# A change to a kernel

A Trainium2 kernel in raw Bass. Each change is traced through the code before it is run; then its result is given, and at the end why.

## The inputs

From the reference program:

~~~python
kernel_name = 'mk_flamingo_gated_d2_seqx_r4_e5d1b3'
~~~

The reference program's inputs, by name, type and shape:

~~~text
x: float32 [8, 100, 256]
ctx_768: float32 [8, 361, 192]
g_xattn: float32 [2]
g_ffn: float32 [2]
L0_xattn_Wq: float32 [256, 256]
L0_xattn_bq: float32 [256]
L0_xattn_Wk: float32 [192, 256]
L0_xattn_bk: float32 [256]
L0_xattn_Wv: float32 [192, 256]
L0_xattn_bv: float32 [256]
L0_xattn_W1: float32 [256, 512]
L0_xattn_b1: float32 [512]
L0_xattn_W2: float32 [512, 256]
L0_xattn_b2: float32 [256]
L0_ffn_w_router: float32 [256, 8]
L0_ffn_w1: float32 [8, 256, 1024]
L0_ffn_b1: float32 [8, 1024]
L0_ffn_w2: float32 [8, 1024, 256]
L0_ffn_b2: float32 [8, 256]
L1_xattn_W_d2v: float32 [256, 192]
L1_xattn_b_d2v: float32 [256]
L1_xattn_W_img: float32 [256, 256]
L1_xattn_b_img: float32 [256]
L1_xattn_W_txt: float32 [256, 256]
L1_xattn_b_txt: float32 [256]
L1_xattn_W_att0: float32 [128, 256]
L1_xattn_b_att0: float32 [128]
L1_xattn_W_att1: float32 [128, 256]
L1_xattn_b_att1: float32 [128]
L1_xattn_W_f1: float32 [1024, 512]
L1_xattn_b_f1: float32 [1024]
L1_xattn_W_f2: float32 [256, 1024]
L1_xattn_b_f2: float32 [256]
L1_ffn_sim_matrix: float32 [256, 16]
L1_ffn_gates: float32 [16]
L1_ffn_q_proj: float32 [16, 256, 128]
L1_ffn_k_proj: float32 [16, 256, 128]
L1_ffn_v_proj: float32 [16, 256, 128]
L1_ffn_o_proj: float32 [16, 128, 256]
~~~

## The kernel

This version passes the check below. Parts that the changes do not touch are left out, as marked.

~~~python
from contextlib import ExitStack
import concourse.bass as bass
import numpy as np
from concourse import mybir
ALU = mybir.AluOpType
ACT = mybir.ActivationFunctionType
AX = mybir.AxisListType
F32 = mybir.dt.float32
BF16 = mybir.dt.bfloat16
I32 = mybir.dt.int32
U32 = mybir.dt.uint32
RMAX = bass.bass_isa.ReduceOp.max
RADD = bass.bass_isa.ReduceOp.add
P = 128
B, N, D = 8, 100, 256
T = B * N
HT = T // 2
M, DT = 361, 192
KC = DT // 2
H, HD = 16, 16
CH = [(0, 121), (121, 121), (242, 119)]
CW = 121
F0 = 512
E0, FE = 8, 1024
KF = FE // P
SLOTS = P
OVER = T // SLOTS
TILES = E0 + OVER
E1, HE = 16, 128
BIT_F = 1024
STAGE = 14004
VW = HD + 1
UNITS = 13
OWN = (0, 3, 6)
MAGIC = 12582912.0
EPS = 1e-5
BIG = 1e30
CONST = {}
# ... lines 39 to 43 left out
CONST_W = _at
COLS = {"bq": 0, "bk": 2, "b1": 4, "d2v": 8, "img": 10, "att": 12, "txt": 14, "f1": 16, "bv": 24}
COLS_W = 28
ROWS = {"bv": (0, 256), "b2": (256, 512), "att": (512, 768), "f2": (768, 1024),
        "gates": (1024, 1040), "gx": (1040, 1042), "gf": (1042, 1044)}
ROWS_W = 1044
TERN = {}
# ... lines 51 to 55 left out
TERN_W = _at
TERN_NAMES = list(TERN)
RAW = {}
# ... lines 59 to 62 left out
def shape_constants():
    c = np.zeros((P, CONST_W), np.float32)
    def put(name, value):
        a, b = CONST[name]
        c[:, a:b][:value.shape[0]] = value
# ... lines 68 to 73 left out
    put("lower", np.tile((e[None, :] < e[:, None]).astype(np.float32).reshape(1, -1), (P, 1)))
    put("bounds", np.tile(np.arange(1, OVER + 1, dtype=np.float32) * SLOTS, (P, 1)))
    put("base", np.tile(e.astype(np.float32) * SLOTS, (P, 1)))
    put("rev8", np.tile((E0 - e).astype(np.float32), (P, 1)))
    put("rev16", np.tile((E1 - np.arange(E1)).astype(np.float32), (P, 1)))
    put("over", np.tile(np.arange(OVER, dtype=np.float32), (P, 1)))
    return c
def flamingo(nc, d):
    ctx = ExitStack()
    with ctx:
        def sb(name, shape, dt=F32):
            return ctx.enter_context(nc.sbuf_tensor(name, shape, dt))
        def sem(name):
            return ctx.enter_context(nc.semaphore(name))
# ... lines 88 to 99 left out
        kvt_region = sb("kvt", [P, 3 * B * 2 * P])
        kvt = kvt_region[0:CW, :].rearrange("p (c b a n) -> p c b a n", c=3, b=B, a=2)
        avg = sb("avg", [P, 2, B])
        w_a = sb("w_a", [P, 1552])
# ... lines 104 to 108 left out
        banks = ctx.enter_context(nc.psum_tensor("bank", [P, 8, 512], F32))
        psum = [banks[:, i, :] for i in range(8)]
        def const(name, n=P):
            a, b = CONST[name]
            return consts[0:n, a:b]
        ident = const("ident")
        def raw(name):
            p, w, _ = TERN[name]
            return stage[0:p, RAW[name]:RAW[name] + w]
        def weight(name):
            p, w, at = TERN[name]
            return tern[0:p, at:at + w]
        ctx_a = region[:, 0:5776].rearrange("p (k b m) -> p k b m", k=2, b=B)
        qa = region[:, 5776:8664].bitcast(BF16).rearrange("p (k b m) -> p k b m", k=2, b=B)
        qb = region[:, 8664:11552].bitcast(BF16).rearrange("p (k b m) -> p k b m", k=2, b=B)
        kvT_cols = kvT[:, :, :, :].rearrange("p k b m -> p (k b m)")
        kT = kvt_region[:, 0:2 * B * M].rearrange("p (k b m) -> p k b m", k=2, b=B)
        v_all = stage[0:CW, STAGE - 3 * B * H * VW:].rearrange("p (r c h w) -> p r c h w", r=B, c=3, h=H)
        v_b = [v_all[:, B - 1 - b] for b in range(B)]
        xT_cols = xT[:, :, :].rearrange("p k t -> p (k t)")
        qm = [xT_cols[:, u * 8 * N:(u + 1) * 8 * N].rearrange("p (t j n) -> p t j n", t=2, j=4) for u in range(2)]
        probsT = [cols_of[0:CW, a:a + 12 * 4 * N].rearrange("p (c i n) -> p c i n", c=3, i=4)
                  for cols_of, a in ((region, 5776), (kvT_cols, 0))]
        nmT = [kvT_cols[:, 5200 + 200 * u:5400 + 200 * u].bitcast(BF16) for u in range(2)]
        zo = kvT_cols[:, 4800:5200]
        at = [0]
        def cut(n):
            at[0] += n
            return stage[:, at[0] - n:at[0]]
        qT = xn_region[:, 0:2 * T].rearrange("p (k t) -> p k t", k=2)
        h0T = stage[:, 9000:9000 + 4 * T].rearrange("p (m t) -> p m t", m=4)
        w_q = w_a[:, 0:512].rearrange("p (k n) -> p k n", k=2)
        w_k = w_a[0:KC, 512:1024].rearrange("p (k n) -> p k n", k=2)
        w_v = w_a[0:KC, 1024:1536].rearrange("p (k n) -> p k n", k=2)
# ... lines 143 to 148 left out
        at[0] = 6144
# ... lines 150 to 152 left out
        xsT = [cut(D).rearrange("p (k s) -> p k s", k=2) for _ in range(2)]
        hsT = [cut(KF * SLOTS).rearrange("p (m s) -> p m s", m=KF) for _ in range(2)]
        ys = [cut(D) for _ in range(2)]
        y_tok = cut(B * D)[0:N].rearrange("p (b n) -> p b n", b=B)
        at[0] = 0
# ... lines 158 to 160 left out
        bprobs = [cut(M)[0:N] for _ in range(3)]
        bprobsT = [cut(3 * N)[0:CW] for _ in range(2)]
        qavg = cut(B).bitcast(BF16).rearrange("p (k b) -> p k b", k=2)
        q_tmp = cut(2 * T)
        h1T = region[:, 0:8 * T].rearrange("p (m t) -> p m t", m=8)
        q1T = region[:, 8 * T:8 * T + 4 * T].bitcast(BF16).rearrange("p (m t) -> p m t", m=8)
        at[0] = 0
# ... lines 168 to 173 left out
        def cut_r(n):
            at_r[0] += n
            return region[:, at_r[0] - n:at_r[0]]
# ... lines 177 to 189 left out
        nmax = sb("nmax", [N, 2, H])
        nres = sb("nres", [N, H])
        recip = sb("recip", [N, H])
        ones_bf = sb("ones_bf", [P, CW], BF16)
        ident_bf = sb("ident_bf", [N, N], BF16)
        psums = sb("psums", [N, B, H])
# ... lines 196 to 217 left out
        sig = sb("sig", [N, E1])
        nsq = sb("nsq", [N, B])
        zero_tile = sb("zero_tile", [P, D])
        S = {n: sem(n) for n in (
            "small_in", "x_in", "raw_in", "ctx_half_in0", "ctx_half_in1", "ffn_in", "w_abs", "w_abs_all", "tern_ready",
            "ln_var", "ln_std", "ln_out", "ln_turned", "xT_ready",
            "max_part", "max_all", "quantised", "layer_mm", "layer_out", "kv_mm", "kv_out",
            "q_mm", "q_out",
            "pv_mm", "o_out",
            "h0_mm", "h0_out", "y0_mm", "x1_done",
            "logit_mm", "logit_a", "logit_e", "onehot_done", "rank_mm", "slot_done", "te_done", "zeroed",
            "scattered", "w1_in0", "w1_in1", "w2_in0", "w2_in1", "xs_in0", "xs_in1", "xs_turned", "xs_out",
            "h_mm", "h_out_a", "h_out_v", "y_mm", "y_out", "y_stored0", "y_stored1", "y_free", "gathered0", "gathered1", "gathered2", "gathered3", "x2_done",
            "txt_mm", "txt_out", "fsum_done", "bs_mm", "bmax", "bexp", "bnorm", "bturned", "bturn_out",
            "bpv_mm", "f_done", "f1_mm", "f1_out", "q1_done", "f2_mm", "h1_scale", "h1_scaled", "x3_done",
            "sq_done", "simsq_done", "simn_mm", "lg_mm", "lg_act", "lg_vec", "w_done", "wT_mm", "wT_out",
            "wT_stored", "w0_mm", "p_in0", "p_in1", "wb_in0", "wb_in1", "xw_done", "qkv_mm", "qkv_out",
            "vt_mm", "vt_out", "ls_mm", "lmax", "lexp", "lnorm", "lturned", "lturn_out", "lpv_mm", "o_ready",
            "o_in0", "o_in1", "wz_in0", "wz_in1", "z_done", "out_mm", "yT_out", "y_turned", "x4_done",
            "out_stored", "dve_step", "act_step", "gates_done", "unit_max", "thresholds", "pool_step", "below_done", "large_in", "large_abs", "zero_tile_set",
            "w_kv_in", "ctx_mm", "ctx_out", "v_ones", "qm_done", "x_mm", "x_max", "nm_done", "y_mm_a", "y_out_a", "zo_out",
            "t_mm", "on_done", "f_mm", "txt_ready", "consts_bf", "w1_small_in")}
        block = ctx.enter_context(nc.Block())
        def add_out(dve, a, b):
            dve.wait_ge(S["bpv_mm"], B * a + b + 1)
            dst = fT[:, :, b * N:(b + 1) * N]
            dve.scalar_tensor_tensor(dst, psum[5 + b % 2][:, None, 0:N].to_broadcast([P, 2, N]), 0.1, dst,
                                     ALU.mult, ALU.add).then_inc(S["f_done"], 1)
        @block.sync
        def _(sp):
# ... lines 248 to 265 left out
            def load_expert(u, e):
                sp.dma_start(e_w1[u], d["e_w1"][e]).then_inc(S[f"w1_in{u}"], 16)
            def load_expert_2(u, e):
                sp.dma_start(e_w2[u], d["e_w2"][e]).then_inc(S[f"w2_in{u}"], 16)
            def load_bias(u, e):
                sp.dma_start(e_b1[u], d["e_b1"][e]).then_inc(S[f"w2_in{u}"], 16)
                sp.dma_start(e_b2[u], d["e_b2"][bass.ds(e, 1), :].to_broadcast([P, D])).then_inc(S[f"w2_in{u}"], 16)
            sp.wait_ge(S["quantised"], 3)
            for u in range(2):
# ... lines 275 to 279 left out
            def reload(u, t, e):
                sp.wait_ge(S["h_mm"], t * 2 - 2)
                load_expert(u, e)
                sp.wait_ge(S["y_mm"], t - 1)
                load_expert_2(u, e)
                sp.wait_ge(S["y_out"], t + 1)
                load_bias(u, e)
            with sp.Fori(1, E0 // 2) as i:
# ... lines 288 to 294 left out
            def load_weights(u, e):
                sp.dma_start(w_bc[u], d["w_dram"][bass.ds(e, 1), :].to_broadcast([P, T])).then_inc(S[f"wb_in{u}"], 16)
            def load_proj(u, e):
                sp.dma_start(p_w[u], d["p_qkv"][e]).then_inc(S[f"p_in{u}"], 16)
# ... lines 299 to 311 left out
            def load_out(u, e):
                sp.dma_start(w_bc[u], d["w_dram"][bass.ds(e, 1), :].to_broadcast([P, T])).then_inc(S[f"wz_in{u}"], 16)
            def load_out_w(u, e):
                sp.dma_start(o_w[u], d["p_o"][e]).then_inc(S[f"o_in{u}"], 16)
# ... lines 316 to 323 left out
                    sp.wait_ge(S["out_mm"], i * 2 + (u + 1))
                    load_out_w(u, i * 2 + u)
            for b in range(B):
                sp.wait_ge(S["x4_done"], b + 1)
                sp.dma_start(d["out"][b], x[:, b, :]).then_inc(S["out_stored"], 16)
            sp.wait_ge(S["out_stored"], 16 * B)
        @block.gpsimd
        def _(pool):
            def reduce_all(n, col, op):
                pool.wait_ge(S["max_part"], n)
                pool.partition_all_reduce(scol[:, col + 1:col + 2], scol[:, col:col + 1], P, op)\
                    .then_inc(S["max_all"], 1)
            pool.sem_inc(S["y_free"], 2)
            pool.memset(zero_tile[:, :], 0.0).then_inc(S["zero_tile_set"], 1)
            reduce_all(1, 0, RMAX)
            pool.wait_ge(S["w_abs"], 1)
            pool.partition_all_reduce(wabs[:, 7:12], wabs[:, 0:5], P, RADD).then_inc(S["w_abs_all"], 1)
            def below(name):
                i, p = TERN_NAMES.index(name), TERN[name][0]
                return pool.tensor_scalar(weight(name), raw(name), ws[0:p, 1, i:i + 1], None, ALU.is_lt)
            def spread_q(b):
                if b >= 2:
                    pool.wait_ge(S["y_mm_a"], UNITS * (b - 1))
                pool.tensor_tensor(qm[b % 2], qT[:, :, None, b * N:(b + 1) * N].to_broadcast([P, 2, 4, N]),
                                   const("quadmask")[:, None, :, None].to_broadcast([P, 2, 4, N]),
                                   ALU.mult).then_inc(S["qm_done"], 1)
# ... lines 350 to 369 left out
            pool.wait_ge(S["zero_tile_set"], 1)
            for t in range(TILES + 2):
                pool.dma_start(d["x_slots"][t * SLOTS:(t + 1) * SLOTS, :], zero_tile[:, :])\
                    .then_inc(S["zeroed"], 16)
            pool.wait_ge(S["zeroed"], 16 * (TILES + 2))
            pool.wait_ge(S["slot_done"], 1)
            for b in range(B):
                pool.indirect_dma_start(out=d["x_slots"], out_offset=bass.IndirectOffsetOnAxis(
                    ap=slot_of[:, b:b + 1], axis=0), in_=xn[:, b, :], in_offset=None).then_inc(S["scattered"], 16)
            pool.wait_ge(S["scattered"], 16 * B)
            def load_tile(u, t):
                pool.dma_start(xs[u], d["x_slots"][bass.ds(t * SLOTS, SLOTS), :]).then_inc(S[f"xs_in{u}"], 16)
            load_tile(0, 0)
            load_tile(1, 1)
            with pool.Fori(0, TILES // 2) as i:
                for u in range(2):
                    t = i * 2 + u
                    pool.wait_ge(S["xs_turned"], i * 2 + (u + 1))
                    load_tile(u, i * 2 + (u + 2))
                    pool.wait_ge(S["y_out"], i * 2 + (u + 3))
                    pool.dma_start(d["y_slots"][bass.ds(t * SLOTS, SLOTS), :], ys[u])\
                        .then_inc(S[f"y_stored{u}"], 16)
                    pool.wait_ge(S[f"y_stored{u}"], i * 16 + 16)
                    pool.sem_inc(S["y_free"], 1)
            for u in range(2):
                pool.wait_ge(S[f"xs_in{u}"], 16 * (TILES // 2 + 1))
            for b in range(B):
                pool.indirect_dma_start(out=y_tok[:, b, :], out_offset=None, in_=d["y_slots"],
                                        in_offset=bass.IndirectOffsetOnAxis(ap=slot_of[:, b:b + 1], axis=0))\
                    .then_inc(S[f"gathered{b // 2}"], 16)
            reduce_all(4, 12, RMAX)
            reduce_all(5, 16, RMAX)
            reduce_all(6, 20, RMAX)
        @block.vector
        def _(dve):
            steps = [0]
            def link(ins):
                steps[0] += 1
                ins.then_inc(S["dve_step"], 1)
                dve.wait_ge(S["dve_step"], steps[0])
            def token_stats(b):
                return dve.bn_stats(stats[:, b, :], x[:, b, :])
            def layernorm(k, last_stats):
                link(last_stats)
                for b in range(B):
                    ins = dve.bn_aggr(mv[:, b, :], stats[:, b, :])
                link(ins)
                dve.tensor_scalar(var[:, :], mv[:, :, 1], EPS, None, ALU.add).then_inc(S["ln_var"], 1)
                dve.wait_ge(S["ln_std"], k)
                link(dve.reciprocal(rstd[:, :], std[:, :]))
                for b in range(B):
                    dve.tensor_scalar(xn[:, b, :], x[:, b, :], mv[:, b, 0:1], rstd[:, b:b + 1],
                                      ALU.subtract, ALU.mult).then_inc(S["ln_out"], 1)
            def scale_of(n, col, w):
                dve.wait_ge(S["max_all"], n)
                link(dve.tensor_scalar(scol[:, col + 2:col + 3], scol[:, col + 1:col + 2], 1e-8, 1.0 / 127.0,
                                       ALU.max, ALU.mult))
                link(dve.reciprocal(scol[:, col + 3:col + 4], scol[:, col + 2:col + 3]))
                a = TERN_NAMES.index(w[0])
                link(dve.tensor_scalar(scol[:, 40 + a:40 + a + len(w)], ws[:, 0, a:a + len(w)],
                                       scol[:, col + 2:col + 3], None, ALU.mult))
            def quantise(out, src, tmp, col, p=P):
                link(dve.tensor_scalar(tmp, src, scol[0:p, col + 3:col + 4], MAGIC, ALU.mult, ALU.add))
                return dve.tensor_scalar(out, tmp, MAGIC, None, ALU.subtract)
            dve.sem_inc(S["kv_out"], 6)
            dve.sem_inc(S["h_out_v"], 8)
            dve.sem_inc(S["y_out"], 2)
# ... lines 437 to 440 left out
            def ctx_maximum(h):
                dve.wait_ge(S[f"ctx_half_in{h}"], 16)
                return dve.tensor_reduce(umax[0:KC, h:h + 1], ctx_a[0:KC, :, 4 * h:4 * h + 4], AX.XYZ, ALU.max,
                                         apply_absolute_value=True)
# ... lines 445 to 458 left out
            def thresholds(a, b):
                for i, name in list(enumerate(TERN_NAMES))[a:b]:
                    p, w, _ = TERN[name]
                    ins = dve.tensor_scalar(ws[:, 0, i:i + 1], wabs[:, 7 + i:8 + i], 1.0 / (p * w), 1e-5,
                                            ALU.mult, ALU.max)
                link(ins)
                dve.tensor_scalar(ws[:, 1, a:b], ws[:, 0, a:b], -0.5, None, ALU.mult)
                link(dve.tensor_scalar(wabs[:, a:b], ws[:, 0, a:b], 0.5, None, ALU.mult))
            dve.wait_ge(S["w_abs_all"], 1)
            thresholds(0, 5)
            def above(name):
                i, p = TERN_NAMES.index(name), TERN[name][0]
                dve.scalar_tensor_tensor(weight(name), raw(name), wabs[0:p, i:i + 1],
                                         weight(name), ALU.is_gt, ALU.subtract).then_inc(S["tern_ready"], 1)
            def ternarise(*names):
                for name in names:
                    i, p = TERN_NAMES.index(name), TERN[name][0]
                    link(dve.tensor_scalar(weight(name), raw(name), ws[0:p, 1, i:i + 1], None,
                                           ALU.is_lt))
                    above(name)
# ... lines 479 to 483 left out
            def layer_maxima(stage_n, dst, col):
                with dve.Fori(0, B // 2) as i:
                    for u in range(2):
                        for m in range(2):
                            dve.wait_ge(S["layer_out"], i * 4 + (16 * stage_n + 2 * u + m + 5))
                            dve.tensor_reduce(umax[:, bass.ds(i * 4 + (2 * u + m), 1)],
                                              dst[:, m, i * 2 + u, :], AX.X, ALU.max, apply_absolute_value=True)\
                                .then_inc(S["unit_max"], 1)
                dve.wait_ge(S["unit_max"], 16 * (stage_n + 1))
                dve.tensor_reduce(scol[:, col:col + 1], umax[:, :], AX.X, ALU.max).then_inc(S["max_part"], 1)
            scale_of(1, 0, ("d2v",))
            quantise(qa[0:KC], ctx_a[0:KC], kvT[0:KC, :, :, :], 0, KC).then_inc(S["quantised"], 1)
            layer_maxima(0, kvT, 4)
            scale_of(2, 4, ("img",))
            quantise(qb, kvT[:, :, :, :], kvT[:, :, :, :], 4).then_inc(S["quantised"], 1)
            dve.wait_ge(S["w_abs_all"], 2)
            thresholds(5, 7)
            dve.sem_inc(S["thresholds"], 1)
            def score_maxima(b, w):
                for h in range(2):
                    dve.wait_ge(S["x_mm"], 2 * (4 * b + w) + h + 1)
                    dve.tensor_reduce(nmax[:, b % 2, 4 * w + 2 * h:4 * w + 2 * h + 2],
                                      banks[0:N, 2 * h:2 * h + 2, 0:M], AX.X, ALU.max, negate=True)\
                        .then_inc(S["x_max"], 1)
            def split_maxima(b):
                dve.wait_ge(S["x_max"], 8 * (b + 1))
                nm = nmax[:, b % 2, :].rearrange("p (w i) -> p w i", w=4)
                res = nres[:, :].rearrange("p (w i) -> p w i", w=4)
                hi, mid, lo = (nm3[:, b % 2, :, :, z] for z in range(3))
                link(dve.tensor_copy(hi, nm))
                link(dve.tensor_tensor(res, nm, hi, ALU.subtract))
                link(dve.tensor_copy(mid, res))
                dve.tensor_tensor(lo, res, mid, ALU.subtract).then_inc(S["nm_done"], 1)
            def normalise(b):
                dve.wait_ge(S["t_mm"], b + 1)
                sums = psum[7][0:N, :].rearrange("p (h w) -> p h w", h=H)
                link(dve.reciprocal(recip[:, :], sums[:, :, HD]))
                dve.tensor_tensor(tmp256[:, 0, :].rearrange("p (h w) -> p h w", h=H), sums[:, :, 0:HD],
                                  recip[:, :, None].to_broadcast([N, H, HD]), ALU.mult).then_inc(S["on_done"], 1)
# ... lines 523 to 550 left out
            def over_e(t, n=E0):
                return t[:, :, None].to_broadcast([N, B, n])
            def along_b(row, n=E0):
                return row[:, None, :].to_broadcast([N, B, n])
# ... lines 555 to 580 left out
            dve.tensor_scalar(tile_expert[0:1, :], te[0:1, :], float(E0 - 1), None, ALU.min)\
                .then_inc(S["te_done"], 1)
            link(dve.tensor_scalar(extra[:, :], extra_base[:, :], float(E0 - 1), float(SLOTS), ALU.add, ALU.mult))
            dve.tensor_tensor(rank[:, :, :], rank[:, :, :], onehot[:, :, :], ALU.mult)
            dve.tensor_tensor(l_b[:, :, 0:E0], onehot[:, :, :], along_b(const("base", N)), ALU.mult)
# ... lines 586 to 589 left out
            link(dve.tensor_tensor(r_c[:, :], r_c[:, :], r_b[:, :], ALU.subtract))
            link(dve.scalar_tensor_tensor(r_c[:, :], r_a[:, :], float(SLOTS), r_c[:, :], ALU.is_ge, ALU.mult))
            link(dve.tensor_tensor(r_b[:, :], r_b[:, :], r_a[:, :], ALU.add))
            dve.tensor_tensor(slot_of[:, :], r_b[:, :], r_c[:, :], ALU.add).then_inc(S["slot_done"], 1)
# ... lines 594 to 600 left out
            with dve.Fori(0, B) as b:
                for c, (_, rows_c) in enumerate(CH):
                    dve.wait_ge(S["kv_mm"], b * 3 + (c + 1))
                    for a in range(2):
                        dve.scalar_tensor_tensor(
                            kvt[0:rows_c, c, b, a, :], psum[c][0:rows_c, a * P:(a + 1) * P],
                            scol[0:rows_c, 43 + a:44 + a],
                            rows[0:rows_c, 512 + a * P:512 + (a + 1) * P], ALU.mult, ALU.add)\
                            .then_inc(S["kv_out"], 1)
            with dve.Fori(0, TILES // 2) as i:
                for u in range(2):
                    dve.wait_ge(S["h_mm"], i * 4 + (2 * u + 2))
                    dve.wait_ge(S[f"w2_in{u}"], i * 48 + 48)
                    for m in range(4, 8):
                        dve.tensor_scalar(hsT[u][:, m, :], psum[2 * u + 1][:, (m - 4) * P:(m - 3) * P],
                                          e_b1[u][:, m:m + 1], 0.0, ALU.add, ALU.max).then_inc(S["h_out_v"], 1)
                    dve.wait_ge(S["y_mm"], i * 2 + (u + 1))
                    dve.wait_ge(S["y_free"], i * 2 + (u + 1))
                    dve.tensor_tensor(ys[u], psum[4 + u][:, 0:D], e_b2[u], ALU.add).then_inc(S["y_out"], 1)
            for b in range(B + 1):
                if b < B:
                    dve.wait_ge(S[f"gathered{b // 2}"], 32)
                    dve.scalar_tensor_tensor(x[:, b, :], y_tok[:, b, :], top_w[:, b:b + 1], x[:, b, :],
                                             ALU.mult, ALU.add).then_inc(S["x2_done"], 1)
                if b >= 1:
                    dve.wait_ge(S["x2_done"], b)
                    ins = token_stats(b - 1)
            layernorm(3, ins)
            dve.wait_ge(S["xT_ready"], 12)
            dve.tensor_reduce(scol[:, 12:13], xT[:, :, :], AX.XY, ALU.max, apply_absolute_value=True)\
                .then_inc(S["max_part"], 1)
            scale_of(4, 12, ("txt",))
            quantise(qx.rearrange("p k t -> p (k t)"), xT[:, :, :].rearrange("p k t -> p (k t)"), q_tmp, 12)\
                .then_inc(S["quantised"], 1)
            for a in range(2):
# ... lines 636 to 641 left out
                for n in range(B + 4):
                    if n < B:
                        dve.wait_ge(S["bs_mm"], B * a + n + 1)
                        dve.tensor_reduce(nmax[:, 0, n:n + 1], psum[(B * a + n) % 3][0:N, 0:M], AX.X, ALU.max,
                                          negate=True).then_inc(S["bmax"], 1)
                    if 1 <= n <= B:
                        b = n - 1
# ... lines 649 to 705 left out
            def pick(src, out):
                link(dve.tensor_reduce(r_b[:, :], src[:, :, :], AX.X, ALU.max))
                link(dve.tensor_tensor(l_c[:, :, :], src[:, :, :], over_e(r_b, E1), ALU.is_equal))
                link(dve.tensor_tensor(l_c[:, :, :], l_c[:, :, :], along_b(const("rev16", N), E1), ALU.mult))
                link(dve.tensor_reduce(r_b[:, :], l_c[:, :, :], AX.X, ALU.max))
                link(dve.tensor_tensor(out[:, :, :], l_c[:, :, :], over_e(r_b, E1), ALU.is_equal))
# ... lines 712 to 744 left out
            for n in range(B + 2):
                if n < B:
                    dve.wait_ge(S["ls_mm"], n + 1)
                    dve.tensor_reduce(nmax[:, 0, n:n + 1], psum[n % 3][0:N, 0:N], AX.X, ALU.max, negate=True)\
                        .then_inc(S["lmax"], 1)
                if 1 <= n <= B:
# ... lines 751 to 767 left out
                    dve.tensor_tensor(z_w[u], oT, w_bc[u], ALU.mult).then_inc(S["z_done"], 1)
            for b in range(B):
                dve.wait_ge(S["y_turned"], b + 1)
                dve.scalar_tensor_tensor(x[:, b, :], psum[4 + b % 4][0:N, 0:D], tg[0:N, 3:4], x[:, b, :],
                                         ALU.mult, ALU.add).then_inc(S["x4_done"], 1)
        @block.scalar
        def _(act):
            act.dma_start(x[:, :, :], d["x"].rearrange("b n d -> n b d")).then_inc(S["x_in"], 16)
            for name in TERN_NAMES[:5]:
                act.dma_start(raw(name), d["t_" + name]).then_inc(S["raw_in"], 16)
            act.sem_inc(S["layer_out"], 4)
            act.sem_inc(S["h_out_a"], 8)
            def layernorm(k):
                act.wait_ge(S["ln_var"], k)
                act.activation(std[:, :], var[:, :], ACT.Sqrt).then_inc(S["ln_std"], 1)
                for n in range(4):
                    kk, half = n // 2, n % 2
                    act.wait_ge(S["ln_turned"], 4 * (k - 1) + n + 1)
                    act.copy(xT[:, kk, half * HT:(half + 1) * HT], psum[4 + n][:, 0:HT]).then_inc(S["xT_ready"], 1)
            def context_out(b):
                for m in range(2):
                    act.wait_ge(S["ctx_mm"], 5 * b + m + 1)
                    act.activation(kT[:, m, b, :], psum[(5 * b + m) % 4][:, 0:M], ACT.Identity,
                                   bias=cols[:, 2 + m:3 + m]).then_inc(S["ctx_out"], 1)
                if b == B - 1:
                    act.wait_ge(S["v_ones"], 1)
                for c, (_, rows_c) in enumerate(CH):
                    act.wait_ge(S["ctx_mm"], 5 * b + c + 3)
                    act.copy(v_b[b][0:rows_c, c, :, 0:HD],
                             psum[(5 * b + 2 + c) % 4][0:rows_c, 0:D].rearrange("p (h w) -> p h w", h=H))\
                        .then_inc(S["ctx_out"], 1)
            act.wait_ge(S["small_in"], 16 * 8)
# ... lines 800 to 811 left out
            def layer_out(stage_n, dst, scale_cols, bias, sums=None):
                act.wait_ge(S["quantised"], stage_n + 1)
                with act.Fori(0, B // 2) as i:
                    for u in range(2):
                        for m in range(2):
                            act.wait_ge(S["layer_mm"], i * 4 + (16 * stage_n + 2 * u + m + 1))
                            summed = {} if sums is None else {"accum_out": sums[:, m, bass.ds(i * 2 + u, 1)]}
                            act.activation(dst[:, m, i * 2 + u, :], psum[4 + 2 * u + m][:, 0:M], ACT.Identity,
                                           bias=cols[:, bias + m:bias + m + 1],
                                           scale=scol[:, scale_cols[m]:scale_cols[m] + 1], **summed)\
                                .then_inc(S["layer_out"], 1)
# ... lines 823 to 832 left out
            def heads_out(b):
                act.wait_ge(S["f_mm"], b + 1)
                for k in range(2):
                    act.activation(qT[:, k, b * N:(b + 1) * N], psum[7][:, k * N:(k + 1) * N], ACT.Identity,
                                   bias=cols[:, COLS["bv"] + k:COLS["bv"] + k + 1]).then_inc(S["o_out"], 1)
            for n in range(B + 2):
                if n < B:
                    act.wait_ge(S["y_mm_a"], UNITS * n + 1)
                    act.copy(nmT[n % 2], psum[4 + UNITS * n % 3][:, 0:200].bitcast(BF16)).then_inc(S["y_out_a"], 1)
                for u in range(12):
                    if u == 2 and n >= 2:
                        heads_out(n - 2)
                    if u == 8 and 1 <= n <= B:
                        act.wait_ge(S["pv_mm"], n)
                        act.copy(zo, psum[7][:, 0:4 * N]).then_inc(S["zo_out"], 1)
                    if n < B:
                        c, i = u // 4, u % 4
                        rows_c, y = CH[c][1], UNITS * n + 1 + u
                        act.wait_ge(S["y_mm_a"], y + 1)
                        act.activation(probsT[n % 2][0:rows_c, c, i, :], psum[4 + y % 3][0:rows_c, 0:4 * N], ACT.Exp)\
                            .then_inc(S["y_out_a"], 1)
            for n in range(8):
                m, half = n // 2, n % 2
                act.wait_ge(S["h0_mm"], n + 1)
                act.activation(h0T[:, m, half * HT:(half + 1) * HT], psum[4 + n % 4][:, 0:HT], ACT.Relu,
                               bias=cols[:, 4 + m:5 + m]).then_inc(S["h0_out"], 1)
            layernorm(2)
            act.wait_ge(S["logit_a"], 1)
            act.activation(l_a[:, :, 0:E0], l_a[:, :, 0:E0], ACT.Exp).then_inc(S["logit_e"], 1)
            def turn_tile(u, value):
                act.wait_ge(S["xs_turned"], value)
                act.copy(xsT[u], psum[6 + u][:, 0:D].rearrange("p (k s) -> p k s", k=2)).then_inc(S["xs_out"], 1)
            layer_out(2, kvT, (43, 44), COLS["att"])
            turn_tile(0, 1)
            with act.Fori(0, TILES // 2) as i:
                for u in range(2):
                    act.wait_ge(S["h_mm"], i * 4 + (2 * u + 1))
                    act.wait_ge(S[f"w2_in{u}"], i * 48 + 48)
                    for m in range(4):
                        act.activation(hsT[u][:, m, :], psum[2 * u][:, m * P:(m + 1) * P], ACT.Relu,
                                       bias=e_b1[u][:, m:m + 1]).then_inc(S["h_out_a"], 1)
                    turn_tile(1 - u, i * 2 + (u + 2))
            layernorm(3)
            act.wait_ge(S["quantised"], 4)
            for n in range(4):
                m, half = n // 2, n % 2
                act.wait_ge(S["txt_mm"], n + 1)
                act.activation(fT[:, m, half * HT:(half + 1) * HT], psum[n][:, 0:HT], ACT.Identity,
                               bias=cols[:, 14 + m:15 + m], scale=scol[:, 42:43]).then_inc(S["txt_out"], 1)
            for a in range(2):
                for n in range(B + 3):
                    if n >= 3:
                        b = n - 3
                        act.wait_ge(S["bturned"], B * a + b + 1)
                        if B * a + b >= 2:
                            act.wait_ge(S["bpv_mm"], B * a + b - 1)
                        act.copy(bprobsT[b % 2], psum[3 + b % 2][0:CW, 0:3 * N]).then_inc(S["bturn_out"], 1)
                    if n < B:
                        b, slot = n, (B * a + n) % 3
                        act.wait_ge(S["bmax"], B * a + b + 1)
                        if B * a + b >= 3:
                            act.wait_ge(S["bturned"], B * a + b - 2)
                        act.activation(bprobs[slot], psum[slot][0:N, 0:M], ACT.Exp, bias=nmax[:, 0, b:b + 1],
                                       accum_out=psums[:, 0, b:b + 1]).then_inc(S["bexp"], 1)
            act.wait_ge(S["quantised"], 5)
            for n in range(16):
                m, half = n // 2, n % 2
                act.wait_ge(S["f1_mm"], n + 1)
                act.activation(h1T[:, m, half * HT:(half + 1) * HT], psum[4 + n % 4][:, 0:HT], ACT.Relu,
                               bias=cols[:, 16 + m:17 + m], scale=scol[:, 45:46]).then_inc(S["f1_out"], 1)
            act.activation(sig[:, :], rows[0:N, 1024:1040], ACT.Exp, scale=-1.0).then_inc(S["lg_act"], 1)
            act.wait_ge(S["h1_scale"], 1)
            for m in range(8):
# ... lines 906 to 916 left out
            act.wait_ge(S["lg_vec"], 1)
            act.activation(lg[:, :, :], lg[:, :, :], ACT.Exp).then_inc(S["lg_act"], 1)
            for g in range(2):
                act.wait_ge(S["wT_mm"], g + 1)
# ... lines 921 to 936 left out
        def _(pe):
            pe.sem_inc(S["qkv_mm"], 2)
            pe.sem_inc(S["out_mm"], 2)
            def turn_tokens(k):
                for n in range(4):
                    kk, half = n // 2, n % 2
                    for g in range(4):
                        b = 4 * half + g
                        pe.wait_ge(S["ln_out"], B * (k - 1) + b + 1)
                        ins = pe.transpose(psum[4 + n][:, g * N:(g + 1) * N], xn[:, b, kk * P:(kk + 1) * P],
                                           ident[0:N, 0:N])
                    ins.then_inc(S["ln_turned"], 1)
            def layer(bank, w, src, halves, kk, start=True, stop=True):
                for k in range(kk):
                    ins = pe.matmul(bank, w(k), src(k), start=start and k == 0, stop=stop and k == kk - 1)
                return ins
# ... lines 953 to 976 left out
            for b in range(2, 5):
                project_context(b)
            def context_layer(stage_n, w, src, values=False):
                pe.wait_ge(S["quantised"], stage_n + 1)
                with pe.Fori(0, B // 2) as i:
                    for u in range(2):
# ... lines 983 to 988 left out
                        for c, (c0, rows_c) in enumerate(CH if values else ()):
                            pe.wait_ge(S["kv_out"], i * 12 + (6 * u + 2 * c + 2))
                            for k in range(2):
                                ins = pe.matmul(psum[c][0:rows_c, 0:D], qb[:, k, i * 2 + u, c0:c0 + rows_c],
                                                wkv[:, k], start=k == 0, stop=k == 1)
                            ins.then_inc(S["kv_mm"], 1)
            def ternary(name, n):
                w = weight(name).rearrange("p (k n) -> p k n", n=n)
                return w
# ... lines 998 to 1005 left out
            def score_wave(b, w):
                t, par = w // 2, w % 2
                if w == 0:
                    pe.wait_ge(S["qm_done"], b + 1)
                for i in range(4):
                    if 4 * b + w > 0 and i % 2 == 0:
                        pe.wait_ge(S["x_max"], 2 * (4 * b + w - 1) + i // 2 + 1)
                    at_i = slice(32 * i, 32 * i + 32)
                    ins = pe.matmul(psum[i][0:N, 0:M], qm[b % 2][at_i, t, 2 * (i % 2) + par, :], kT[at_i, t, b, :],
                                    start=True, stop=True)
                    if i % 2 == 1:
                        ins.then_inc(S["x_mm"], 1)
            def turn_maxima(b):
                y = UNITS * b
                if y >= 3:
                    pe.wait_ge(S["y_out_a"], y - 2)
                pe.wait_ge(S["nm_done"], b + 1)
                bank = psum[4 + y % 3][:, 0:200].bitcast(BF16)
                for w in range(4):
                    ins = pe.transpose(bank[:, w * N:(w + 1) * N],
                                       nm3[:, b % 2, w].rearrange("p i z -> p (i z)"), ident_bf[:, :])
                ins.then_inc(S["y_mm_a"], 1)
            def score_unit(b, u):
                c, i = u // 4, u % 4
                (c0, rows_c), y = CH[c], UNITS * b + 1 + u
                if y >= 3:
                    pe.wait_ge(S["y_out_a"], y - 2)
                if u == 0:
                    pe.wait_ge(S["y_out_a"], UNITS * b + 1)
                for t in range(2):
                    bank = psum[4 + y % 3][0:rows_c, t * 2 * N:(t + 1) * 2 * N]
                    at_i = slice(32 * i, 32 * i + 32)
                    pe.matmul(bank, kT[at_i, t, b, c0:c0 + rows_c],
                              qm[b % 2][at_i, t, 2 * (i % 2):2 * (i % 2) + 2, :].rearrange("p j n -> p (j n)"),
                              start=True, stop=False)
                    ins = pe.matmul(bank, ones_bf[32 * i:32 * i + 3, 0:rows_c],
                                    nmT[b % 2][32 * i:32 * i + 3, t * 2 * N:(t + 1) * 2 * N], start=False, stop=True)
                ins.then_inc(S["y_mm_a"], 1)
            def values(b, w):
                t, par = w // 2, w % 2
                if w == 0:
                    pe.wait_ge(S["y_out_a"], UNITS * (b + 1))
                    if b >= 1:
                        pe.wait_ge(S["o_out"], 2 * b)
                for c, (_, rows_c) in enumerate(CH):
                    for i in range(4):
                        ins = pe.matmul(psum[7][32 * i:32 * i + VW, w * N:(w + 1) * N],
                                        v_b[b][0:rows_c, c, 8 * t + 2 * i + par, :],
                                        probsT[b % 2][0:rows_c, c, i, w * N:(w + 1) * N], start=c == 0, stop=c == 2)
                if w == 3:
                    ins.then_inc(S["pv_mm"], 1)
            def turn_values(b):
                pe.wait_ge(S["zo_out"], b + 1)
                heads = psum[7][0:N, :].rearrange("p (t i r z) -> p t r i z", t=2, i=4, r=2)
                for w in range(4):
                    ins = pe.transpose(heads[:, w // 2, w % 2], zo[:, w * N:(w + 1) * N], ident)
                ins.then_inc(S["t_mm"], 1)
            def turn_heads(b):
                pe.wait_ge(S["on_done"], b + 1)
                for k in range(2):
                    ins = pe.transpose(psum[7][:, k * N:(k + 1) * N], tmp256[:, 0, k * P:(k + 1) * P],
                                       ident[0:N, 0:N])
                ins.then_inc(S["f_mm"], 1)
# ... lines 1069 to 1075 left out
            for n in range(B + 2):
# ... lines 1077 to 1092 left out
                if 1 <= n <= B:
                    turn_values(n - 1)
            pe.wait_ge(S["y_out_a"], UNITS * B)
            pe.wait_ge(S["o_out"], 2 * B)
            pe.wait_ge(S["ffn_in"], 16)
# ... lines 1098 to 1121 left out
            pe.matmul(psum[1][0:N, 0:B * E0], const("before", N), oh, start=True, stop=False)
            pe.matmul(psum[1][0:N, 0:B * E0], ones, before, start=False, stop=True).then_inc(S["rank_mm"], 1)
            pe.wait_ge(S["slot_done"], 1)
            context_layer(2, lambda k, m: wa[m][:, k, :], qb, values=True)
            pe.wait_ge(S["kv_out"], 6 * (B + 1))
            pe.wait_ge(S["layer_out"], 52)
            def turn_tile(u):
                for k in range(2):
                    ins = pe.transpose(psum[6 + u][:, k * P:(k + 1) * P], xs[u][:, k * P:(k + 1) * P], ident)
                ins.then_inc(S["xs_turned"], 1)
            pe.wait_ge(S["xs_in0"], 16)
            turn_tile(0)
            with pe.Fori(0, TILES // 2) as i:
                for u in range(2):
                    pe.wait_ge(S[f"w1_in{u}"], i * 16 + 16)
                    pe.wait_ge(S["xs_out"], i * 2 + (u + 1))
                    for m in range(KF):
                        if m == 0:
                            pe.wait_ge(S["h_out_a"], i * 8 + (4 * u + 4))
                        if m == 4:
                            pe.wait_ge(S["h_out_v"], i * 8 + (4 * u + 4))
                        for k in range(2):
                            ins = pe.matmul(psum[2 * u + m // 4][:, (m % 4) * P:(m % 4 + 1) * P],
                                            e_w1[u][:, k, m * P:(m + 1) * P], xsT[u][:, k, :],
                                            start=k == 0, stop=k == 1)
                        if m % 4 == 3:
                            ins.then_inc(S["h_mm"], 1)
                    pe.wait_ge(S[f"xs_in{1 - u}"], i * 16 + (16 if u == 0 else 32))
                    turn_tile(1 - u)
                    pe.wait_ge(S[f"w2_in{u}"], i * 48 + 48)
                    pe.wait_ge(S["y_out"], i * 2 + (u + 1))
                    for m in range(KF):
                        if m % 4 == 0:
                            pe.wait_ge(S["h_out_a" if m == 0 else "h_out_v"], i * 8 + (4 * u + 12))
                        ins = pe.matmul(psum[4 + u][:, 0:D], hsT[u][:, m, :], e_w2[u][:, m, :],
                                        start=m == 0, stop=m == KF - 1)
                    ins.then_inc(S["y_mm"], 1)
            pe.wait_ge(S["y_out"], TILES + 2)
            pe.wait_ge(S["xs_out"], TILES + 1)
            turn_tokens(3)
            pe.wait_ge(S["quantised"], 4)
# ... lines 1163 to 1168 left out
            for a in range(2):
                pe.wait_ge(S["fsum_done"], a + 1)
                pe.wait_ge(S["xT_ready"], 12)
                for n in range(B + 4):
                    if n < B:
                        if B * a + n >= 3:
                            pe.wait_ge(S["bexp"], B * a + n - 2)
                        pe.matmul(psum[(B * a + n) % 3][0:N, 0:M], fsum[:, n * N:(n + 1) * N], kvT[:, a, n, :],
                                  start=True, stop=True).then_inc(S["bs_mm"], 1)
                    if 2 <= n <= B + 1:
                        b = n - 2
# ... lines 1180 to 1236 left out
            for half in range(2):
                pe.wait_ge(S["wT_out"], half + 1)
                pe.matmul(psum[6 + half][:, 0:HT], const("ones")[0:1, 0:P], wT[0:1, half * HT:(half + 1) * HT],
                          start=True, stop=True).then_inc(S["w0_mm"], 1)
            def project(i, u, first, last):
                pe.wait_ge(S[f"p_in{u}"], i * 16 + 16)
                pe.wait_ge(S["xw_done"], i * 2 + (u + 1))
                for j in range(3):
                    for k in range(2):
                        for half in range(2):
                            ins = pe.matmul(psum[2 * j + half][:, 0:HT], p_w[u][:, k, j * HE:(j + 1) * HE],
                                            x_w[u][:, k, half * HT:(half + 1) * HT],
                                            start=first and k == 0, stop=last and k == 1)
                ins.then_inc(S["qkv_mm"], 1)
# ... lines 1251 to 1264 left out
            for n in range(B + 2):
                if n < B:
                    if n >= 3:
                        pe.wait_ge(S["lexp"], n - 2)
                    pe.matmul(psum[n % 3][0:N, 0:N], qkvT[0][:, n * N:(n + 1) * N],
                              qkvT[1][:, n * N:(n + 1) * N], start=True, stop=True).then_inc(S["ls_mm"], 1)
                if 1 <= n <= B:
                    b = n - 1
# ... lines 1273 to 1276 left out
                if n >= 2:
# ... lines 1278 to 1281 left out
                    pe.matmul(psum[5 + b // 4][:, (b % 4) * N:(b % 4 + 1) * N], v_tok[:, b, :], lprobsT[b],
                              start=True, stop=True).then_inc(S["lpv_mm"], 1)
            pe.wait_ge(S["o_ready"], 2)
            def project_out(i, u, first, last):
                pe.wait_ge(S[f"o_in{u}"], i * 16 + 16)
                pe.wait_ge(S["z_done"], i * 2 + (u + 1))
                for m in range(2):
                    for half in range(2):
                        ins = pe.matmul(psum[2 * m + half][:, 0:HT], o_w[u][:, m * P:(m + 1) * P],
                                        z_w[u][:, half * HT:(half + 1) * HT], start=first, stop=last)
                ins.then_inc(S["out_mm"], 1)
# ... lines 1293 to 1307 left out
def kernel(x, ctx_768, g_xattn, g_ffn, **w):
    import concourse.bacc as bacc
    from concourse.bass_utils import run_bass_kernel_spmd
    def cut_k(a, p):
        return np.ascontiguousarray(a.reshape(-1, p, a.shape[-1]).swapaxes(0, 1))
# ... lines 1313 to 1353 left out
    dram = {k: nc.dram_tensor("in_" + k, v.shape, mybir.dt.from_np(v.dtype), kind="ExternalInput").ap()
            for k, v in arrays.items()}
    dram["x_slots"] = nc.dram_tensor("x_slots", ((TILES + 2) * SLOTS, D), F32).ap()
    dram["y_slots"] = nc.dram_tensor("y_slots", (TILES * SLOTS, D), F32).ap()
    dram["w_dram"] = nc.dram_tensor("w_dram", (E1, T), F32).ap()
    dram["out"] = nc.dram_tensor("out", (B, N, D), F32, kind="ExternalOutput").ap()
# ... lines 1360 to 1363 left out
~~~

## The check

Each version is built for the chip and then run in the instruction-level simulator with its race detector on. The run must end, and the outputs must be finite and agree with the reference within bounds. A version can fail by a data race, a semaphore race, a deadlock, NaN or inf, wrong values, a read of memory that it has not written, or a refusal by the build. The simulator fills memory that was never written with NaN and refuses most reads of bytes that still belong to an earlier tile.

## Change 1, to the kernel above

~~~diff
--- before.py
+++ after.py
@@ -127,7 +127,7 @@
         v_b = [v_all[:, B - 1 - b] for b in range(B)]
         xT_cols = xT[:, :, :].rearrange("p k t -> p (k t)")
         qm = [xT_cols[:, u * 8 * N:(u + 1) * 8 * N].rearrange("p (t j n) -> p t j n", t=2, j=4) for u in range(2)]
-        probsT = [cols_of[0:CW, a:a + 12 * 4 * N].rearrange("p (c i n) -> p c i n", c=3, i=4)
+        probsT = [cols_of[0:CW, a:a + 12 * 4 * N].rearrange("p (c g j n) -> p c g j n", c=3, g=4, j=4)
                   for cols_of, a in ((region, 5776), (kvT_cols, 0))]
         nmT = [kvT_cols[:, 5200 + 200 * u:5400 + 200 * u].bitcast(BF16) for u in range(2)]
         zo = kvT_cols[:, 4800:5200]
@@ -227,7 +227,7 @@
             "h0_mm", "h0_out", "y0_mm", "x1_done",
             "logit_mm", "logit_a", "logit_e", "onehot_done", "rank_mm", "slot_done", "te_done", "zeroed",
             "scattered", "w1_in0", "w1_in1", "w2_in0", "w2_in1", "xs_in0", "xs_in1", "xs_turned", "xs_out",
-            "h_mm", "h_out_a", "h_out_v", "y_mm", "y_out", "y_stored0", "y_stored1", "y_free", "gathered0", "gathered1", "gathered2", "gathered3", "x2_done",
+            "h_mm", "h_out_a", "h_out_v", "y_mm", "y_out", "y_stored0", "y_stored1", "gathered0", "gathered1", "gathered2", "gathered3", "x2_done",
             "txt_mm", "txt_out", "fsum_done", "bs_mm", "bmax", "bexp", "bnorm", "bturned", "bturn_out",
             "bpv_mm", "f_done", "f1_mm", "f1_out", "q1_done", "f2_mm", "h1_scale", "h1_scaled", "x3_done",
             "sq_done", "simsq_done", "simn_mm", "lg_mm", "lg_act", "lg_vec", "w_done", "wT_mm", "wT_out",
@@ -333,7 +333,6 @@
                 pool.wait_ge(S["max_part"], n)
                 pool.partition_all_reduce(scol[:, col + 1:col + 2], scol[:, col:col + 1], P, op)\
                     .then_inc(S["max_all"], 1)
-            pool.sem_inc(S["y_free"], 2)
             pool.memset(zero_tile[:, :], 0.0).then_inc(S["zero_tile_set"], 1)
             reduce_all(1, 0, RMAX)
             pool.wait_ge(S["w_abs"], 1)
@@ -383,16 +382,11 @@
             load_tile(1, 1)
             with pool.Fori(0, TILES // 2) as i:
                 for u in range(2):
-                    t = i * 2 + u
                     pool.wait_ge(S["xs_turned"], i * 2 + (u + 1))
                     load_tile(u, i * 2 + (u + 2))
-                    pool.wait_ge(S["y_out"], i * 2 + (u + 3))
-                    pool.dma_start(d["y_slots"][bass.ds(t * SLOTS, SLOTS), :], ys[u])\
-                        .then_inc(S[f"y_stored{u}"], 16)
-                    pool.wait_ge(S[f"y_stored{u}"], i * 16 + 16)
-                    pool.sem_inc(S["y_free"], 1)
             for u in range(2):
                 pool.wait_ge(S[f"xs_in{u}"], 16 * (TILES // 2 + 1))
+                pool.wait_ge(S[f"y_stored{u}"], 16 * (TILES // 2 + 1))
             for b in range(B):
                 pool.indirect_dma_start(out=y_tok[:, b, :], out_offset=None, in_=d["y_slots"],
                                         in_offset=bass.IndirectOffsetOnAxis(ap=slot_of[:, b:b + 1], axis=0))\
@@ -615,7 +609,7 @@
                         dve.tensor_scalar(hsT[u][:, m, :], psum[2 * u + 1][:, (m - 4) * P:(m - 3) * P],
                                           e_b1[u][:, m:m + 1], 0.0, ALU.add, ALU.max).then_inc(S["h_out_v"], 1)
                     dve.wait_ge(S["y_mm"], i * 2 + (u + 1))
-                    dve.wait_ge(S["y_free"], i * 2 + (u + 1))
+                    dve.wait_ge(S[f"y_stored{u}"], i * 16 + 16)
                     dve.tensor_tensor(ys[u], psum[4 + u][:, 0:D], e_b2[u], ALU.add).then_inc(S["y_out"], 1)
             for b in range(B + 1):
                 if b < B:
@@ -777,6 +771,8 @@
                 act.dma_start(raw(name), d["t_" + name]).then_inc(S["raw_in"], 16)
             act.sem_inc(S["layer_out"], 4)
             act.sem_inc(S["h_out_a"], 8)
+            for u in range(2):
+                act.sem_inc(S[f"y_stored{u}"], 16)
             def layernorm(k):
                 act.wait_ge(S["ln_var"], k)
                 act.activation(std[:, :], var[:, :], ACT.Sqrt).then_inc(S["ln_std"], 1)
@@ -846,11 +842,11 @@
                         act.wait_ge(S["pv_mm"], n)
                         act.copy(zo, psum[7][:, 0:4 * N]).then_inc(S["zo_out"], 1)
                     if n < B:
-                        c, i = u // 4, u % 4
+                        c, g = u // 4, u % 4
                         rows_c, y = CH[c][1], UNITS * n + 1 + u
                         act.wait_ge(S["y_mm_a"], y + 1)
-                        act.activation(probsT[n % 2][0:rows_c, c, i, :], psum[4 + y % 3][0:rows_c, 0:4 * N], ACT.Exp)\
-                            .then_inc(S["y_out_a"], 1)
+                        act.activation(probsT[n % 2][0:rows_c, c, g].rearrange("p j n -> p (j n)"),
+                                       psum[4 + y % 3][0:rows_c, 0:4 * N], ACT.Exp).then_inc(S["y_out_a"], 1)
             for n in range(8):
                 m, half = n // 2, n % 2
                 act.wait_ge(S["h0_mm"], n + 1)
@@ -872,6 +868,9 @@
                         act.activation(hsT[u][:, m, :], psum[2 * u][:, m * P:(m + 1) * P], ACT.Relu,
                                        bias=e_b1[u][:, m:m + 1]).then_inc(S["h_out_a"], 1)
                     turn_tile(1 - u, i * 2 + (u + 2))
+                    act.wait_ge(S["y_out"], i * 2 + (u + 3))
+                    act.dma_start(d["y_slots"][bass.ds((i * 2 + u) * SLOTS, SLOTS), :], ys[u])\
+                        .then_inc(S[f"y_stored{u}"], 16)
             layernorm(3)
             act.wait_ge(S["quantised"], 4)
             for n in range(4):
@@ -1026,19 +1025,19 @@
                                        nm3[:, b % 2, w].rearrange("p i z -> p (i z)"), ident_bf[:, :])
                 ins.then_inc(S["y_mm_a"], 1)
             def score_unit(b, u):
-                c, i = u // 4, u % 4
+                c, t, g = u // 4, u // 2 % 2, u % 2
                 (c0, rows_c), y = CH[c], UNITS * b + 1 + u
                 if y >= 3:
                     pe.wait_ge(S["y_out_a"], y - 2)
                 if u == 0:
                     pe.wait_ge(S["y_out_a"], UNITS * b + 1)
-                for t in range(2):
-                    bank = psum[4 + y % 3][0:rows_c, t * 2 * N:(t + 1) * 2 * N]
-                    at_i = slice(32 * i, 32 * i + 32)
-                    pe.matmul(bank, kT[at_i, t, b, c0:c0 + rows_c],
-                              qm[b % 2][at_i, t, 2 * (i % 2):2 * (i % 2) + 2, :].rearrange("p j n -> p (j n)"),
-                              start=True, stop=False)
-                    ins = pe.matmul(bank, ones_bf[32 * i:32 * i + 3, 0:rows_c],
+                bank = psum[4 + y % 3][0:rows_c, 0:4 * N]
+                at_g = slice(64 * g, 64 * g + 64)
+                pe.matmul(bank, kT[at_g, t, b, c0:c0 + rows_c],
+                          qm[b % 2][at_g, t].rearrange("p j n -> p (j n)"), start=True, stop=False)
+                for half in range(2):
+                    i = 2 * g + half
+                    ins = pe.matmul(bank[:, half * 2 * N:(half + 1) * 2 * N], ones_bf[32 * i:32 * i + 3, 0:rows_c],
                                     nmT[b % 2][32 * i:32 * i + 3, t * 2 * N:(t + 1) * 2 * N], start=False, stop=True)
                 ins.then_inc(S["y_mm_a"], 1)
             def values(b, w):
@@ -1051,7 +1050,8 @@
                     for i in range(4):
                         ins = pe.matmul(psum[7][32 * i:32 * i + VW, w * N:(w + 1) * N],
                                         v_b[b][0:rows_c, c, 8 * t + 2 * i + par, :],
-                                        probsT[b % 2][0:rows_c, c, i, w * N:(w + 1) * N], start=c == 0, stop=c == 2)
+                                        probsT[b % 2][0:rows_c, c, 2 * t + i // 2, 2 * (i % 2) + par, :],
+                                        start=c == 0, stop=c == 2)
                 if w == 3:
                     ins.then_inc(S["pv_mm"], 1)
             def turn_values(b):
~~~

### Trace

1. The hunks, in order.
- `probsT`: the view of 4800 columns becomes `p (c g j n)`, in `region` at 5776 and `kvT_cols` at 0.
- Semaphore list: `y_free` goes.
- Pool start: `sem_inc(y_free, 2)` goes.
- Pool tile loop: the `y_slots` store and its waits go; a final wait on `y_stored{u}` is added.
- Vector: the wait before `ys[u]` moves from `y_free` to `y_stored{u}`.
- Scalar start: `sem_inc` of 16 on both `y_stored`.
- Scalar softmax: `Exp` writes `probsT[n % 2][0:rows_c, c, g]`.
- Scalar expert loop: waits on `y_out` and issues the store.
- Tensor `score_unit`: one K=64 matmul over 400 columns, then two K=3 matmuls on column halves, banks 4 to 6.
- Tensor `values`: a new index into `probsT`.

2. Counts of `y_stored`. T = 800, so OVER = 6, TILES = 14, and the loop makes 7 trips of two. Each `y_stored{u}` receives 16 from `act.sem_inc(S[f"y_stored{u}"], 16)` and 7 stores of 16, which is 128. The pool waits for `16 * (TILES // 2 + 1)` = 128, so the gathers follow every store. The vector engine waits for `i * 16 + 16`: 16 at i=0 (the seed), 64 at i=3 (the seed and three stores), 112 at i=6 (six stores). Each value means that the previous store from `ys[u]` has landed before the buffer is overwritten.

3. Can two increments meet one wait on `y_stored{u}`? Store i on slot u is issued after `act.wait_ge(S["y_out"], i * 2 + (u + 3))`. With the seed `dve.sem_inc(S["y_out"], 2)`, value t+3 means that `ys` of tile t is written. That write follows the vector wait for `i * 16 + 16`, so store i-1 has already posted its full 16. One store per semaphore is in flight, and a partial count cannot be completed by a later store. The seed precedes the first store both in scalar order and through the vector wait.

The Trainium skill's DMA page says a DMA semaphore should be dedicated and 0 at first DMA use; here it stands at 16. The thresholds stay at multiples of 16 and each increment has a unique position in the order, so the printed counts stay sound. That warning is a residual risk.

4. Does the scalar engine's new wait close a cycle? For t=0 it writes the lower half of `hsT[0]`, turns tile 1 on `xs_turned` >= 2, then waits for `y_out` >= 3. The tensor engine's order is h(0), turn(1), y(0). Turn(1) needs `xs_in1` = 16, already loaded by the pool. y(0) needs `h_out_a` and `h_out_v` >= 12, already produced without the scalar engine passing the new wait. The vector engine then needs `y_mm` >= 1 and `y_stored0` >= 16, both available.

At a middle trip, t=6, the wait is for 9, and the same pieces of tile 6 precede it. At t=13, tile 14 is the last turned, with `xs_turned` = 15, and `y_out` >= 16 is the vector engine's last increment. There is no cycle.

5. Did the removed pool waits protect something else? `load_tile(u, i * 2 + (u + 2))` still follows `xs_turned` >= t+1, so the transpose has read `xs[u]`. The last loads are tiles 14 and 15, inside `(TILES + 2) * SLOTS` rows. That same transpose waited for the previous load's semaphore, so the `xs_in` loads do not overlap on one semaphore. `y_tok` is still filled only after both store semaphores reach 128. Stage memory reused later follows `gathered`, and hence every read of `ys`.

6. The new store's operands: source `ys[u]`, an SBUF tile of 256 fp32 columns; destination 128 rows of `y_slots`, last row 14*128 = 1792, exactly the tensor. It is a plain copy from the scalar queue, which the Trainium skill lists as HWDGE. The register-dependent offset uses the same `bass.ds` form in DRAM as the sync engine's loads.

7. Indices of the softmax. `score_unit` has `t, g = u // 2 % 2, u % 2`, so u % 4 = 2t+g, which is the scalar engine's `g`. For u=0, t=0 and g=0; for u=6, c=1, t=1, g=0; for u=11, c=2, t=1, g=1. `values` reads `2 * t + i // 2` and `2 * (i % 2) + par`. For w=3, i=3 these are 3 and 3: rows 64 to 127, t=1, quarter 3. The earlier operand for that head was `qm` j = 2*(3%2)+1 = 3. The head placement agrees. The view gives n = 4800/48 = 100, and all 400 columns are written by the `Exp`.

8. Does K=64 mix heads? `qm[b % 2][at_g, t]` is q times `quadmask`, fully written by `spread_q`. The unchanged wave chooses j = 2*(i%2)+par for 32-row group i, which is consistent with one active quarter of 16 rows per 64. The filling of the mask is left out in `shape_constants`, so the exact zeros are not seen. With that mask, column j contains only its own 16 rows, and 64 rows give the same sums. The partition starts are 0 and 64, and 400 columns fit one bank.

9. The accumulation bits. The K=64 matmul uses `start=True` over columns 0:400 and leaves their bits set. Half 0 accumulates in 0:200 and half 1 in 200:400, both with `start=False`. Neither clears the other. `nmT` row 32i, columns t*200 to t*200+200, holds par 0 and 1 of head group i. Output half = i%2 matches j. The maxima therefore go to the right scores.

10. Do the two K=3 matmuls collide? For g=0 they start at rows 0 and 32 and write disjoint columns of one bank. The earlier unit kept a single row group per bank. The Trainium skill's PSUM page warns that different row tiles writing one bank and quadrant at once can collide on silicon. This is a real hazard for a device. The stated check is a simulator run, where both instructions sit on one tensor queue; the TensorE page states that matmuls start and complete in program order. Their bytes are disjoint, and each overlaps only the earlier K=64 write, so values and the final `y_mm_a` increment stay ordered. Whether the simulator flags row-tile conflicts inside one queue is not shown.

11. Unit reuse: y=3 in bank 4 waits for `y_out_a` >= 1, and the last, y=103, waits for 101. The increments still number 13 per batch, so `UNITS` stays right. No other tensor writer shares banks 4 to 6 without these waits in the printed lines.

12. Weighing: the store move is balanced in counts and has no cycle, and the head mapping is right. The riskiest new access is the pair of K=3 writes from two row groups into one bank. On the printed lines it closes in the simulator through queue order and the disjoint slice `half * 2 * N:(half + 1) * 2 * N`, though a bank-conflict report there would be the first failure. The seeded DMA semaphore comes second. The forecast is a pass, with substantial doubt.

Verdict before the run: it passes the check (chance of passing: 59 in 100).

### Result

The version failed with a data race.

~~~text
PsumBankConflict: PSUM bank conflict (core 0): PE WRITE(bank) and the earlier PE WRITE(bank) both use PSUM bank 5, partitions 0-31, and nothing orders them: the earlier instruction is PE instruction #194 and engine PE is only synchronized with PE instructions through #192. PSUM collision: two Tensor Engine matmuls from different row tiles (stationary operands at SBUF partitions 0 and 32, tiling mode 32x128) write the same PSUM bank quadrant (partitions 0-120 and 0-120) without ordering. The PE array runs different row tiles of one tiling mode concurrently; on trn2 this is NRT error 1004 (PSUM_COLLISION) at 4 or more fp32 columns per matmul and silently wrong sums at 1-2 columns.
Prior Instruction I-2975 :  PE Matmult out=[dt.float32@bank_set+2560:[[4096, 121], [1, 200]]] in=[dt.bfloat16@kvT_set+10400:[[11552, 3], [1, 200]], dt.bfloat16@ones_bf_set:[[121, 3], [1, 121]]] start_tensor_calc=False stop_tensor_calc=True tile_size=(32, 128) tile_position=(0, 0) 
Current Instruction I-2976 :  PE Matmult out=[dt.float32@bank_set+2760:[[4096, 121], [1, 200]]] in=[dt.bfloat16@kvT_set+380064:[[11552, 3], [1, 200]], dt.bfloat16@ones_bf_set+3872:[[121, 3], [1, 121]]] start_tensor_calc=False stop_tensor_calc=True tile_size=(32, 128) tile_position=(32, 0)  update:S[y_mm_a]++1
~~~

## Trying a fix

Step 10 named this hazard: PE #194 (I-2975, row tile 0) and I-2976 (row tile 32) are the two K=3 matmuls of `score_unit`, both in bank 5. The repair makes half 1 wait for half 0's completion; queue order does not.

~~~diff
--- before.py
+++ after.py
@@ -237,5 +237,5 @@
             "out_stored", "dve_step", "act_step", "gates_done", "unit_max", "thresholds", "pool_step", "below_done", "large_in", "large_abs", "zero_tile_set",
             "w_kv_in", "ctx_mm", "ctx_out", "v_ones", "qm_done", "x_mm", "x_max", "nm_done", "y_mm_a", "y_out_a", "zo_out",
-            "t_mm", "on_done", "f_mm", "txt_ready", "consts_bf", "w1_small_in")}
+            "t_mm", "on_done", "f_mm", "txt_ready", "consts_bf", "w1_small_in", "half_mm")}
         block = ctx.enter_context(nc.Block())
         def add_out(dve, a, b):
@@ -1038,4 +1038,7 @@
                 for half in range(2):
                     i = 2 * g + half
+                    if half == 1:
+                        ins.then_inc(S["half_mm"], 1)
+                        pe.wait_ge(S["half_mm"], 12 * b + u + 1)
                     ins = pe.matmul(bank[:, half * 2 * N:(half + 1) * 2 * N], ones_bf[32 * i:32 * i + 3, 0:rows_c],
                                     nmT[b % 2][32 * i:32 * i + 3, t * 2 * N:(t + 1) * 2 * N], start=False, stop=True)
~~~

Half 0 posts `half_mm` on completion, and half 1 waits for `12 * b + u + 1`, ending at 96, so the two row tiles cannot overlap. Each increment follows the previous unit's wait. The semaphore takes the place of the removed `y_free`. The new risk is a left-out call order other than unit by unit, which the `y` counts already make unlikely. A later fault in the moved store or the seeded `y_stored` semaphores could still have been hidden. Chance of passing: 84 in 100.

The patched version stopped with an error in the simulator.

~~~text
RuntimeError: I-2977: start=False matmul into bank outside an open accumulation group in that PSUM bank (none started, already stopped, or the data belongs to another group): missing start=True?
~~~

### A second try, on top of the first

The first try's bank conflict is no longer reported, and an error of the change that it hid now shows. I-2977 is a `start=False` matmul without an open accumulation group; one instruction number beyond the old I-2976, it is likely half 1 of the same unit, moved by the added wait. The K=64 matmul opens one group over columns 0:400 of the bank with `start=True, stop=False`. Half 0 then closes it with `stop=True`, and half 1 comes with `start=False` into the stopped group. The change caused this by putting both halves under one start while keeping `stop=True` on each. Only half 1 may stop the group. A `start=True` on half 1 would instead overwrite the scores in its columns. The wait on `half_mm` must stay.

~~~diff
--- before.py
+++ after.py
@@ -1042,5 +1042,6 @@
                         pe.wait_ge(S["half_mm"], 12 * b + u + 1)
                     ins = pe.matmul(bank[:, half * 2 * N:(half + 1) * 2 * N], ones_bf[32 * i:32 * i + 3, 0:rows_c],
-                                    nmT[b % 2][32 * i:32 * i + 3, t * 2 * N:(t + 1) * 2 * N], start=False, stop=True)
+                                    nmT[b % 2][32 * i:32 * i + 3, t * 2 * N:(t + 1) * 2 * N],
+                                    start=False, stop=half == 1)
                 ins.then_inc(S["y_mm_a"], 1)
             def values(b, w):
~~~

The group opened by the K=64 matmul now stays open through half 0 and is closed by half 1, the last write before `y_mm_a`. The sums do not change, since `stop` has no effect on the data. The risk is that the simulator tracks groups by columns and calls 0:200 unfinished when `Exp` reads 0:400; the message speaks of the bank, which argues against it. The moved store has not been reached yet. Chance of passing: 82 in 100.

The patched version passed the check.

The run confirms that the patched version passes the check; it was not run on a chip. It cures the collision: `half_mm` holds half 1 until half 0 completes, giving up that overlap in every unit. The call order behind `12 * b + u + 1` rests on left-out lines. `stop=half == 1` meets the simulator's group rule and changes no data, so on its own it only quiets the check. The first try ran the `half_mm` wait without it; no run tested `stop=half == 1` without the wait, or the moved store on its own.

## Why change 1 failed

The deciding rule is in the Trainium skill's PSUM page: different row tiles of one tiling mode must not write one bank and quadrant unsynchronised. Disjoint columns do not help. Before the change both passes of the `t` loop used the same i = u % 4, so the matmuls of a unit shared one row group, and each pass opened and closed its own group with its own `start=True` and `stop=True`.

The second fault falls under a rule of the simulator: as the message puts it, a `start=False` matmul must not fall outside an open accumulation group in its PSUM bank, so for these matmuls, which share one `start=True` on the same bank and quadrants, only the last write may carry `stop=True`. On a chip that flag changes nothing, since the PSUM page measured no effect of `last_mm`.

The first fault is real on a chip too: for such writes the page measured error 1004 at four or more fp32 columns per matmul.

The trace in hindsight. Step 10 went wrong. It found the exact pair, "start at rows 0 and 32 and write disjoint columns of one bank", and cited the warning, then set it aside because "matmuls start and complete in program order". That order does not stop overlap: the TensorE page has matmuls of different row groups running concurrently, with starts about 4 ns apart, and the PSUM page's collision is per bank and quadrant, not per byte. The step also separated the device from the check, although the stated check runs the simulator with its race detector on and fails a version for a data race. Step 12 then closed the hazard with the disjoint slice, which the cited page rules out.

Step 9 followed `start` and the bits but not `stop`. Its sums are right, yet `start=False, stop=True` inside `for half in range(2)` closes the shared group before half 1 arrives, and the simulator refuses that.

The counts in steps 2, 4, 7 and 11 hold on recount. The second risk named, `y_stored{u}` seeded to 16 against the DMA page's rule of 0 at first DMA use, remains in the patched version; its chip behaviour is not run.

To carry over. When a change spreads small-K matmuls over several row tiles, check that two different row tiles of one tiling mode never write the same PSUM bank and quadrant without a wait or an explicit drain between them. Program order on the tensor queue and disjoint columns do not protect them. Where several matmuls then share one `start=True` on the same bank and quadrants, check also, for the simulator's group rule, that only the last of them carries `stop=True`.
